# A change to a kernel

A Trainium2 kernel in raw Bass. Each change is traced through the code before it is run; then its result is given, and at the end why.

## The inputs

From the reference program:

~~~python
kernel_name = 'mk_adj_preln_d1_adj_r2_c952da'
_drawn_inputs = setup_inputs
def setup_inputs(seed: int=0):
    np.random.seed(seed)
    _w = jnp.asarray
    def _rec_inputs():
        import jax
        import jax.numpy as jnp
        _gk = jax.random.key(seed)
        x = -0.0001538 + 1 * jax.random.normal(jax.random.fold_in(_gk, 1), (128, 128, 384), jnp.float32)
        _a = jax.random.bernoulli(jax.random.fold_in(_gk, 2), 0.03125, (128, 128, 128))
        _a = jnp.logical_or(_a, jnp.swapaxes(_a, -1, -2))
        _a = jnp.logical_or(_a, jnp.eye(128, dtype=bool))
        _af = _a.astype(jnp.float32)
        _af = _af * jax.random.uniform(jax.random.fold_in(_gk, 3), (128, 128, 128), jnp.float32, 0.05, 0.999992)
        adj = _af
        return (x, adj)
    x, adj = _rec_inputs()
    def _L0_gnn_setup():
        import jax, jax.numpy as jnp
        import numpy as np
        B, N, D, H = (8, 512, 384, 12)
        HD = D // H
        def _split_heads(x):
            b, n, _ = x.shape
            return x.reshape(b, n, H, HD).transpose(0, 2, 1, 3)
        key = jax.random.key(seed)
        ks = jax.random.split(key, 10)
        input_graph = jax.random.normal(ks[0], (B, N, D), dtype=jnp.float32)
        u = jax.random.uniform(ks[1], (B, N, N), dtype=jnp.float32)
        keep = jax.random.uniform(ks[2], (B, N, N)) < 0.15
        adj = jnp.where(keep, u, 0.0)
        s = 1.0 / np.sqrt(D)
        Wq = jax.random.normal(ks[3], (D, D), dtype=jnp.float32) * s
        bq = jnp.zeros((D,), dtype=jnp.float32)
        Wk = jax.random.normal(ks[4], (D, D), dtype=jnp.float32) * s
        bk = jnp.zeros((D,), dtype=jnp.float32)
        Wv = jax.random.normal(ks[5], (D, D), dtype=jnp.float32) * s
        bv = jnp.zeros((D,), dtype=jnp.float32)
        beta = jnp.asarray(0.1, dtype=jnp.float32)
        return {'input_graph': input_graph, 'adj': adj, 'Wq': Wq, 'bq': bq, 'Wk': Wk, 'bk': bk, 'Wv': Wv, 'bv': bv, 'beta': beta}
    _L0_gnn_all = _L0_gnn_setup()
    _L0_gnn_in = {k: v for k, v in _L0_gnn_all.items() if k in ('Wq', 'bq', 'Wk', 'bk', 'Wv', 'bv', 'beta')}
    del _L0_gnn_all
    return {'x': x, 'adj': adj, 'L0_gnn_Wq': _L0_gnn_in['Wq'], 'L0_gnn_bq': _L0_gnn_in['bq'], 'L0_gnn_Wk': _L0_gnn_in['Wk'], 'L0_gnn_bk': _L0_gnn_in['bk'], 'L0_gnn_Wv': _L0_gnn_in['Wv'], 'L0_gnn_bv': _L0_gnn_in['bv'], 'L0_gnn_beta': _L0_gnn_in['beta']}
def setup_inputs(seed=0):
    import zlib
    import numpy as np
    out = dict(_drawn_inputs(seed))
    spreads = {'L0_gnn_bq': (0.0, 0.744), 'L0_gnn_bk': (0.0, 0.8), 'L0_gnn_bv': (0.0, 0.1)}
    factors = {}
    for name, (base, spread) in spreads.items():
        noise = np.random.default_rng([zlib.crc32(name.encode()), seed]).standard_normal(out[name].shape)
        drawn = base * np.exp(spread * noise) if base else spread * noise
        out[name] = jnp.asarray(drawn.astype(out[name].dtype))
    for name, factor in factors.items():
        out[name] = (out[name] * factor).astype(out[name].dtype)
    return out
~~~

## The kernel

This version passes the check below. Parts that the changes do not touch are left out, as marked.

~~~python
from contextlib import ExitStack
import concourse.bass as bass
from concourse import mybir
F32 = mybir.dt.float32
F32R = mybir.dt.float32r
BF16 = mybir.dt.bfloat16
FP16 = mybir.dt.float16
I32 = mybir.dt.int32
ALU = mybir.AluOpType
ACT = mybir.ActivationFunctionType
AX = mybir.AxisListType
HEADS = 12
EPS = 1e-5
MASKED = -9000000000000000.0
EXPONENT = 0x7F800000
SHRINK = 4.0
BINADE = 1 << 23
def graph_attention_kernel(nc, x, adj, wq, bq, wk, bk, wv, bv, beta, out):
    GRAPHS, N, D = x.shape
    P = 128
    HD = D // HEADS
    HPC = P // HD
    CH = D // P
    G = 4
    STEPS = GRAPHS // G
    TOK = G * N
    SLOTS = G * CH
    CHUNKS = STEPS * SLOTS
    LAG = CH
    SCALE = float(HD) ** -0.5
    VW = HD + 1
    BLOCKS = {"q": (0, 1, 0), "k": (0, 0, 1)}
    STACK = 3 * HD
    assert N == P and TOK == 512 and HPC * N == 512
    UNITS = ([("q", c) for c in range(CH)] + [("k", c) for c in range(CH)] + [("v", j) for j in range(G)])
    NB = len(UNITS)
    QK = 2 * CH
    PARTS = ((0, 0), (1, 0), (0, 1))
    MMS = CH * len(PARTS)
    ATOMS = []
    for o, (kind, n) in enumerate(UNITS):
        ATOMS += [(o, m, D if kind == "v" else TOK) for m in range(MMS)]
    TOTAL = sum(a[2] for a in ATOMS)
    PIECES = [[] for _ in range(SLOTS)]
# ... lines 45 to 52 left out
    PB = 3
    def bank_of(s, o):
        return (NB * s + o) % PB
    XB = 4
    ENDED = [[o for o, a, b in PIECES[u] if b == MMS] for u in range(SLOTS)]
    x_v = x.rearrange("(s j) t d -> s t j d", j=G)
    adj_v = adj.rearrange("(s j) q k -> s q j k", j=G)
    out_v = out.rearrange("(s j) t d -> s j t d", j=G)
    with ExitStack() as ctx:
        def sb(name, shape, dt):
            return ctx.enter_context(nc.sbuf_tensor(name, shape, dt))
        def sem(name):
            return ctx.enter_context(nc.semaphore(name))
# ... lines 66 to 68 left out
        b_row = sb("b_row", [P, 2, D], F32)
        bound = sb("bound", [P, 2, D], F32)
        gap = sb("gap", [P, 2, D], I32)
        b_scaled = sb("b_scaled", [P, 2, D], F32)
        bias_qk = sb("bias_qk", [P, 2, CH], F32)
        v_bound = sb("v_bound", [P, HEADS], F32)
        v_scale = sb("v_scale", [P, HEADS], F32)
        bv_row = sb("bv_row", [P, D], F32)
        beta_col = sb("beta_col", [P, 1], F32)
        half = sb("half", [P, G], F32)
        xs = sb("xs", [P, XB, G, D], F32)
        adjs = sb("adjs", [P, G, N], F32)
        mask = sb("mask", [P, 2, G, N], F32)
# ... lines 82 to 93 left out
        kT = sb("kT", [P, 2, CH, TOK], FP16)
        q_st = sb("q_st", [P, 2, HPC, CH, TOK], FP16)
        k_st = sb("k_st", [P, 2, HPC, CH, TOK], FP16)
        w_raw = (k_st[:].rearrange("p a i c t -> p (a i c t)").bitcast(F32)[:, 0:CH * 3 * D]
                 .rearrange("p (c n) -> p c n", c=CH))
        w_sq = (q_st[:].rearrange("p a i c t -> p (a i c t)").bitcast(BF16)[:, 0:CH * 3 * D]
                .rearrange("p (n c d) -> p n c d", n=3, c=CH))
        v_f = sb("v_f", [P, 2, D], F32)
        v1 = sb("v1", [P, 2, G, HEADS, VW], FP16)
# ... lines 103 to 108 left out
        on = sb("on", [P, 2, D], F32)
        ps_s = ctx.enter_context(nc.psum_tensor("ps_s", [P, 512], F32))
        ps_t = [ctx.enter_context(nc.psum_tensor(f"ps_t{b}", [P, 512], F32)) for b in range(2)]
        ps_p = [ctx.enter_context(nc.psum_tensor(f"ps_p{b}", [P, 512], F32)) for b in range(PB)]
        ps_o = [ctx.enter_context(nc.psum_tensor(f"ps_o{b}", [P, 512], F32)) for b in range(2)]
        ps_n = [ps_o[0], ps_o[1], ps_t[0]]
        ps_b = [ps_s, ps_t[1]]
        ps_h = ps_p
        w_in = [sem(f"w_in{n}") for n in range(3)]
        b_in = sem("b_in")
        bv_in = sem("bv_in")
        beta_in = sem("beta_in")
        x_in = [sem(f"x_in{b}") for b in range(XB)]
        adj_in = sem("adj_in")
        q_in = sem("q_in")
        k_in = sem("k_in")
        stored = [sem(f"stored{b}") for b in range(2)]
        consts_set = sem("consts_set")
        ident_zeroed = sem("ident_zeroed")
        w_squared = sem("w_squared")
        w_summed = sem("w_summed")
        qk_scaling = sem("qk_scaling")
        v_scaling = sem("v_scaling")
        b_scaled_done = sem("b_scaled_done")
        b_turned = sem("b_turned")
        bias_set = sem("bias_set")
        wq_scaled = sem("wq_scaled")
        wk_scaled = sem("wk_scaled")
        wv_scaled = sem("wv_scaled")
        w_high = sem("w_high")
        w_low = sem("w_low")
        stats_done = sem("stats_done")
        var_done = sem("var_done")
        eps_added = sem("eps_added")
        rstd_done = sem("rstd_done")
        shift_done = sem("shift_done")
        normed = sem("normed")
        mask_parts = sem("mask_parts")
        mask_done = sem("mask_done")
# ... lines 148 to 170 left out
        def wait(eng, s, value):
            if value > 0:
                eng.wait_ge(s, value)
        def run_steps(step):
            for s in range(STEPS + 1):
                step(s, s % 2)
# ... lines 177 to 183 left out
        def rows_of(row):
            return row.rearrange("(o d) -> o d", o=1).broadcast_to([P, D])
        W_COLS = [slice(n * D, (n + 1) * D) for n in range(3)]
        def heads_first(row):
            return row.rearrange("p (i e) -> p e i", i=HPC)
        def dims_first(row):
            return row.rearrange("p (e i) -> p e i", i=HPC)
        block = ctx.enter_context(nc.Block())
        @block.sync
        def _(sp):
            for n, src in enumerate((wq, wk, wv)):
                sp.dma_start(w_raw[:, :, W_COLS[n]], src.rearrange("(c p) n -> p c n", p=P)).then_inc(w_in[n], 16)
                if n == 0:
                    for i, row in enumerate((bq, bk)):
                        sp.dma_start(b_row[:, i, :], rows_of(row)).then_inc(b_in, 16)
            sp.dma_start(bv_row[:], rows_of(bv)).then_inc(bv_in, 16)
            sp.dma_start(beta_col[:], beta.broadcast_to([P, 1])).then_inc(beta_in, 16)
            sp.dma_start(adjs[:], adj_v[0]).then_inc(adj_in, 16)
            for s in range(1, XB - 1):
                sp.dma_start(xs[:, s], x_v[s]).then_inc(x_in[s], 16)
            def spread(s, par, kind, c):
                n, src, dst, landed = (0, qT, q_st, q_in) if kind == "q" else (1, kT, k_st, k_in)
                wait(sp, scores_done, SLOTS * (s - 1))
                sp.nop(nofuse=True)
                sp.wait_ge(qk_low, QK * s + CH * n + c + 1)
                sp.nop(nofuse=True)
                for b, part in enumerate(BLOCKS[kind]):
                    sp.dma_start(dst[HD * b:HD * (b + 1), par, :, c, :], src[:, part, c, :]).then_inc(landed, 16)
# ... lines 212 to 215 left out
            def turn_tokens(s, par, half):
                rows = slice(G // 2 * half, G // 2 * (half + 1))
                wait(sp, proj_done, NB * (s - 1))
                sp.nop(nofuse=True)
                sp.wait_ge(h_low, G * (s - 1) + G // 2 * (half + 1))
                sp.nop(nofuse=True)
                sp.dma_start_transpose(hT[:, par, rows].rearrange("p j a c t -> p (j a c) t"),
                                       h_parts[:, rows].rearrange("p j a d -> p (j a d)")).then_inc(hT_in, 16)
            def step(s, par):
                proj, attend = 0 <= s <= STEPS - 1, 1 <= s <= STEPS
                if 2 <= s <= STEPS:
                    store(s - 2, 1)
                ahead = s + XB - 1
                if ahead < STEPS:
                    wait(sp, xb_done, G * s)
                    wait(sp, normed, G * s)
                    sp.nop(nofuse=True)
# ... lines 233 to 265 left out
        def _(pool):
# ... lines 267 to 273 left out
            def rstd_of(s, par):
                wait(pool, var_done, G * (s + 1))
                wait(pool, normed, G * s)
                pool.nop(nofuse=True)
                pool.tensor_scalar(var_eps[:], mean_var[:, par, :, 1], SHRINK * SHRINK, SHRINK * SHRINK * EPS, ALU.mult,
                                   ALU.add).then_inc(eps_added, 1)
                pool.tensor_scalar(neg_mean[:], mean_var[:, par, :, 0], -1.0, None, ALU.mult).then_inc(eps_added, 1)
                pool.wait_ge(eps_added, 2 * (s + 1))
                pool.tensor_tensor(rstd[:], var_eps[:], half[:], ALU.pow).then_inc(rstd_done, 1)
                pool.wait_ge(rstd_done, s + 1)
                pool.tensor_tensor(shift[:], neg_mean[:], rstd[:], ALU.mult).then_inc(shift_done, 1)
            def split_tokens(s, j):
                pool.wait_ge(normed, G * s + j + 1)
                wait(pool, hT_in, 32 * (s - 1))
                pool.nop(nofuse=True)
                pool.tensor_copy(h_parts[:, j, 0], hn[:, j]).then_inc(h_high, 1)
                pool.wait_ge(h_high, G * (s - 1) + j + 1)
                pool.tensor_tensor(h_parts[:, j, 1], hn[:, j], h_parts[:, j, 0], ALU.subtract).then_inc(h_low, 1)
            def mask_of(s, par):
                pool.wait_ge(adj_in, 16 * (s + 1))
                wait(pool, biased_done, HPC * SLOTS * (s - 1))
                pool.nop(nofuse=True)
                wait(pool, mask_done, s)
                pool.tensor_scalar(mask[:, par], adjs[:], 0.0, MASKED, ALU.is_le, ALU.mult).then_inc(mask_parts, 1)
                pool.tensor_scalar(weighted[:], adjs[:], beta_col[:, 0:1], None, ALU.mult).then_inc(mask_parts, 1)
                pool.wait_ge(mask_parts, 2 * (s + 1))
                pool.tensor_tensor(mask[:, par], mask[:, par], weighted[:], ALU.add).then_inc(mask_done, 1)
            def add_bias(s, par, j):
                pool.wait_ge(x_in[s % XB], 16 * (s // XB + 1))
                wait(pool, added, G * (s - 2) + j + 1)
                pool.tensor_tensor(xb[:, par, j, :], xs[:, s % XB, j, :], bv_row[:], ALU.add).then_inc(xb_done, 1)
            def split_v(s, par, j):
                wait(pool, pv_done, SLOTS * (s - 2) + CH * (j + 1))
                pool.wait_ge(v_copied, G * s + j + 1)
                pool.nop(nofuse=True)
                v32 = v_f[:, j % 2].rearrange("p (h d) -> p h d", d=HD)
                pool.tensor_copy(v1[:, par, j, :, 0:HD], v32).then_inc(v_high, 1)
                pool.wait_ge(v_high, G * s + j + 1)
                pool.tensor_tensor(v2[:, par, j], v32, v1[:, par, j, :, 0:HD], ALU.subtract).then_inc(v_split, 1)
            def add_x(s, par, j):
                pool.wait_ge(scaled, G * s + j + 1)
                pool.wait_ge(xb_done, G * s + j + 1)
                pool.tensor_tensor(on[:, j % 2, :], on[:, j % 2, :], xb[:, par, j, :], ALU.add).then_inc(added, 1)
            def step(s, par):
                proj, attend = 0 <= s <= STEPS - 1, 1 <= s <= STEPS
                older = 2 <= s <= STEPS
                if 1 <= s <= STEPS:
                    split_v(s - 1, 1 - par, G - 1)
                if proj:
                    add_bias(s, par, 0)
                    add_bias(s, par, 1)
                if s == 0:
                    rstd_of(1, 1)
                if 0 <= s <= STEPS - 2:
                    split_tokens(s + 1, 0)
                    split_tokens(s + 1, 1)
                if older:
                    add_x(s - 2, par, 2)
                if 0 <= s <= STEPS - 2:
                    split_tokens(s + 1, 2)
                    split_tokens(s + 1, 3)
                if proj:
                    add_bias(s, par, 2)
                if older:
                    add_x(s - 2, par, 3)
                if proj:
                    add_bias(s, par, 3)
                    mask_of(s, par)
                if attend:
                    add_x(s - 1, 1 - par, 0)
                if proj:
                    split_v(s, par, 0)
                    split_v(s, par, 1)
                    split_v(s, par, 2)
                if s <= STEPS - 3:
                    rstd_of(s + 2, par)
                if attend:
                    add_x(s - 1, 1 - par, 1)
                if s == STEPS:
                    add_x(s - 1, 1 - par, 2)
                    add_x(s - 1, 1 - par, 3)
            rstd_of(0, 0)
            w_c = w_raw[:, :, W_COLS[1]]
            pool.wait_ge(w_squared, 2)
            pool.wait_ge(qk_scaling, 9)
            pool.tensor_tensor(w_c, w_c, gap[:, 1:2, :].bitcast(F32).broadcast_to([P, CH, D]),
                               ALU.mult).then_inc(wk_scaled, 1)
            pool.wait_ge(w_squared, 3)
            pool.wait_ge(v_scaling, 6)
            for c in range(CH):
                w_c = w_raw[:, c, W_COLS[2]].rearrange("p (h d) -> p h d", d=HD)
                pool.tensor_tensor(w_c, w_c, v_scale[:].rearrange("p (h o) -> p h o", o=1).broadcast_to([P, HEADS, HD]),
                                   ALU.mult).then_inc(wv_scaled, 1)
            for par in range(2):
                for j in range(G):
                    pool.tensor_copy(v1[:, par, j, :, HD], v_scale[:]).then_inc(consts_set, 1)
            pool.wait_ge(bv_in, 16)
            pool.wait_ge(beta_in, 16)
            run_steps(step)
        @block.tensor
        def _(pe):
# ... lines 375 to 389 left out
            def project(s, par, o, first, end):
                kind, n = UNITS[o]
                bank = ps_p[bank_of(s, o)]
                if first == 0:
                    bank_free(s, o)
                if first == 0 and n == 0 and s == 0:
                    pe.wait_ge(w_low, CH * (("q", "k", "v").index(kind) + 1))
                for m in range(first, end):
                    c, (a, b) = m // len(PARTS), PARTS[m % len(PARTS)]
                    if o == 0 and s == 0 and m % len(PARTS) == 0:
                        pe.wait_ge(first_low, c + 1)
                    if o == 0 and m == 0 and s >= 1:
                        pe.wait_ge(hT_in, 32 * s)
                    if kind == "v":
                        dst, stationary, moving = bank[:, 0:D], hT[:, par, n, a, c, :], w[:, b, c, 2 * D:3 * D]
# ... lines 405 to 441 left out
            def step(s, par):
                proj = 0 <= s <= STEPS - 1
                for u in range(SLOTS + (LAG + 3 if s == STEPS else 0)):
                    scored, turning, valued = (chunk(s, par, u, behind) for behind in (0, 1, 3))
                    if scored:
                        scores(*scored, (u - LAG) % 2)
                    if valued:
                        values_of(*valued, (u - LAG - 3) % 2)
                    if turning:
                        turn_probs(turning[0], (u - LAG - 1) % 2)
                    if proj:
                        for o, first, end in PIECES[u]:
                            project(s, par, o, first, end)
            pe.wait_ge(consts_set, 3)
            for n in range(3):
                pe.wait_ge(w_squared, n + 1)
                for c in range(CH):
                    mm = pe.matmul(ps_n[n][:, 0:D], ones[:], w_sq[:, n, c, :], start=c == 0, stop=c == CH - 1)
                mm.then_inc(w_summed, 1)
            for c in range(CH):
                turn_first(ps_h[c], c)
            for n in range(2):
                pe.wait_ge(b_scaled_done, n + 1)
                for c in range(CH):
                    mm = pe.transpose(ps_b[n][:, c * P:(c + 1) * P], b_scaled[:, n, c * P:(c + 1) * P], ident[:])
                mm.then_inc(b_turned, 1)
            run_steps(step)
        @block.scalar
        def _(act):
            act.dma_start(xs[:, 0], x_v[0]).then_inc(x_in[0], 16)
            def exps(n, odd):
                wait(act, turned, n - 1)
                for i in range(HPC):
                    act.wait_ge(biased_done, HPC * n + i + 1)
                    act.activation(probs[:, odd, i, :], biased[:, odd, i, :], ACT.Exp,
                                   bias=neg_max[:, odd, i:i + 1], scale=-1.0).then_inc(exp_done, 1)
# ... lines 478 to 481 left out
            def normalise(s, par, j):
                act.wait_ge(shift_done, s + 1)
                if s == 1:
                    act.wait_ge(h_turned, CH)
                wait(act, h_low, G * (s - 2) + j + 1)
                act.activation(hn[:, j, :], xs[:, s % XB, j, :], ACT.Relu, bias=shift[:, j:j + 1],
                               scale=rstd[:, j:j + 1]).then_inc(normed, 1)
# ... lines 489 to 505 left out
            def step(s, par):
                proj, ahead = 0 <= s <= STEPS - 1, 0 <= s <= STEPS - 2
                for u in range(SLOTS + (LAG + 1 if s == STEPS else 0)):
                    scored, turning = (chunk(s, par, u, behind) for behind in range(2))
                    if scored:
                        exps(scored[0], (u - LAG) % 2)
                    if turning:
                        p_high(turning[0], (u - LAG - 1) % 2)
                    if proj:
                        for o in ENDED[u]:
                            high_part(s, par, o)
                    first = 3 if s == 0 else 1
                    if ahead and first <= u < first + G:
                        normalise(s + 1, 1 - par, u - first)
            for n in range(3):
                act.wait_ge(w_in[n], 16)
                act.activation(w_sq[:, n], w_raw[:, :, W_COLS[n]], ACT.Square).then_inc(w_squared, 1)
            for j in range(G):
                normalise(0, 0, j)
            def weights_high(n, ready, count):
                act.wait_ge(ready, count)
                for c in range(CH):
                    out, raw = w[:, 0, c, W_COLS[n]], w_raw[:, c, W_COLS[n]]
                    if n < 2:
                        out, raw = dims_first(out), heads_first(raw)
                    act.activation(out, raw, ACT.Copy, scale=SHRINK).then_inc(w_high, 1)
            weights_high(0, wq_scaled, 1)
            for c in range(CH):
                first_high_part(ps_h[c], c)
            weights_high(1, wk_scaled, 1)
            weights_high(2, wv_scaled, CH)
            act.wait_ge(bias_set, 2)
            run_steps(step)
        @block.vector
        def _(dve):
            def moments(s, j):
                dve.wait_ge(x_in[s % XB], 16 * (s // XB + 1))
                wait(dve, var_done, G * (s - 1) + j + 1)
                dve.bn_stats(stats[:, j, :], xs[:, s % XB, j, :]).then_inc(stats_done, 1)
            def variance(s, par, j):
                wait(dve, rstd_done, s - 1)
                dve.wait_ge(stats_done, G * s + j + 1)
                dve.nop(nofuse=True)
                dve.bn_aggr(mean_var[:, par, j, :], stats[:, j, :]).then_inc(var_done, 1)
            def first_low_part(bank, c):
                dve.wait_ge(first_high, c + 1)
                dve.tensor_tensor(hT[:, 0, :, 1, c, :], bank[:].rearrange("p (j t) -> p j t", t=N),
                                  hT[:, 0, :, 0, c, :], ALU.subtract).then_inc(first_low, 1)
# ... lines 554 to 574 left out
            def p_low(n, odd):
                dve.wait_ge(p_high_done, n + 1)
                dve.tensor_tensor(pT[:, odd, 1], ps_t[odd][:].rearrange("p (h q) -> p h q", q=N), pT[:, odd, 0],
                                  ALU.subtract).then_inc(p_low_done, 1)
            def stats_in(s, u):
                if s == 0:
                    if u in (2, 3):
                        return [(1, 2 * (u - 2)), (1, 2 * (u - 2) + 1)]
                    return [(2, 2 * (u - 8)), (2, 2 * (u - 8) + 1)] if u in (8, 9) else []
                at = {0: 0, 1: 1, 9: 2, 10: 3}
                return [(s + 2, at[u])] if s <= STEPS - 3 and u in at else []
# ... lines 586 to 591 left out
            def scale_out(g, j):
                dve.wait_ge(inverted, G * g + j + 1)
                wait(dve, stored[j % 2], 16 * (G // 2 * g + j // 2))
                dve.tensor_tensor(on[:, j % 2, :].rearrange("p (h d) -> p h d", d=HD), outputs(j)[:, :, 0:HD],
                                  inv_sum[:, j % 2, :].rearrange("p (h o) -> p h o", o=1).broadcast_to([P, HEADS, HD]),
                                  ALU.mult).then_inc(scaled, 1)
            def step(s, par):
                proj, ahead = 0 <= s <= STEPS - 1, 0 <= s <= STEPS - 2
                for u in range(SLOTS + (LAG + 3 if s == STEPS else 0)):
                    scored, turned_late, valued = (chunk(s, par, u, behind) for behind in (0, 2, 3))
                    ended = valued is not None and valued[3] % CH == CH - 1
                    if scored:
                        bias_scores(*scored, (u - LAG) % 2)
# ... lines 605 to 616 left out
            for j in range(G):
                moments(0, j)
                variance(0, 0, j)
            dve.wait_ge(b_in, 16 * 2)
            dve.scalar_tensor_tensor(out=bound[:, 0, :], in0=b_row[:, 0, :], scalar=SCALE * SCALE, in1=b_row[:, 0, :],
                                     op0=ALU.mult, op1=ALU.mult).then_inc(qk_scaling, 1)
            dve.tensor_tensor(bound[:, 1, :], b_row[:, 1, :], b_row[:, 1, :], ALU.mult).then_inc(qk_scaling, 1)
            for n, scale in enumerate((D * SCALE * SCALE, float(D))):
                dve.wait_ge(w_summed, n + 1)
                dve.wait_ge(qk_scaling, n + 1)
                dve.scalar_tensor_tensor(out=bound[:, n, :], in0=ps_n[n][:, 0:D], scalar=scale, in1=bound[:, n, :],
                                         op0=ALU.mult, op1=ALU.add).then_inc(qk_scaling, 1)
            dve.wait_ge(qk_scaling, 4)
            dve.tensor_scalar(gap[:], bound[:].bitcast(I32), EXPONENT, None, ALU.bitwise_and).then_inc(qk_scaling, 1)
            dve.wait_ge(qk_scaling, 5)
            dve.tensor_tensor(gap[:, 0, :], gap[:, 1, :], gap[:, 0, :], ALU.subtract).then_inc(qk_scaling, 1)
            dve.wait_ge(qk_scaling, 6)
            dve.tensor_scalar(gap[:, 1, :], gap[:, 0, :], 2, -BINADE, ALU.arith_shift_right,
                              ALU.bitwise_and).then_inc(qk_scaling, 1)
            dve.wait_ge(qk_scaling, 7)
            dve.tensor_scalar(gap[:, 0, :], gap[:, 1, :], float(127 * BINADE), None, ALU.add).then_inc(qk_scaling, 1)
            dve.wait_ge(qk_scaling, 8)
            dve.tensor_scalar(gap[:, 1, :], gap[:, 0, :], -1.0, float(254 * BINADE), ALU.mult, ALU.add).then_inc(qk_scaling, 1)
            w_c = w_raw[:, :, W_COLS[0]]
            dve.scalar_tensor_tensor(out=w_c, in0=w_c, scalar=SCALE,
                                     in1=gap[:, 0:1, :].bitcast(F32).broadcast_to([P, CH, D]), op0=ALU.mult,
                                     op1=ALU.mult).then_inc(wq_scaled, 1)
            dve.scalar_tensor_tensor(out=dims_first(b_scaled[:, 0, :]), in0=heads_first(b_row[:, 0, :]), scalar=SCALE,
                                     in1=heads_first(gap[:, 0, :].bitcast(F32)), op0=ALU.mult,
                                     op1=ALU.mult).then_inc(b_scaled_done, 1)
            dve.wait_ge(qk_scaling, 9)
            dve.tensor_tensor(dims_first(b_scaled[:, 1, :]), heads_first(b_row[:, 1, :]),
                              heads_first(gap[:, 1, :].bitcast(F32)), ALU.mult).then_inc(b_scaled_done, 1)
            def weights_low(n):
                for c in range(CH):
                    low, raw, high = w[:, 1, c, W_COLS[n]], w_raw[:, c, W_COLS[n]], w[:, 0, c, W_COLS[n]]
                    if n < 2:
                        low, raw, high = dims_first(low), heads_first(raw), dims_first(high)
                    dve.wait_ge(w_high, CH * n + c + 1)
                    dve.scalar_tensor_tensor(out=low, in0=raw, scalar=SHRINK, in1=high, op0=ALU.mult,
                                             op1=ALU.subtract).then_inc(w_low, 1)
            first_low_part(ps_h[0], 0)
            weights_low(0)
            for c in range(1, CH):
                first_low_part(ps_h[c], c)
            for n in range(2):
                dve.wait_ge(b_turned, n + 1)
                dve.tensor_copy(bias_qk[:, n, :], ps_b[n][:, 0:D].rearrange("p (c r) -> p c r", r=P)[:, :, 0]).then_inc(bias_set, 1)
            dve.wait_ge(w_summed, 3)
            dve.tensor_reduce(v_bound[:], ps_n[2][:, 0:D].rearrange("p (h d) -> p h d", d=HD), AX.X,
                              ALU.max).then_inc(v_scaling, 1)
            v_bits, scale_bits = v_bound[:].bitcast(I32), v_scale[:].bitcast(I32)
            dve.wait_ge(v_scaling, 1)
            dve.tensor_scalar(scale_bits, v_bits, EXPONENT, None, ALU.bitwise_and).then_inc(v_scaling, 1)
            dve.wait_ge(v_scaling, 2)
            dve.tensor_scalar(v_bits, scale_bits, -1.0, float(147 * BINADE), ALU.mult, ALU.add).then_inc(v_scaling, 1)
            dve.wait_ge(v_scaling, 3)
            dve.tensor_scalar(scale_bits, v_bits, 1, -BINADE, ALU.arith_shift_right, ALU.bitwise_and).then_inc(v_scaling, 1)
            dve.wait_ge(v_scaling, 4)
            dve.tensor_scalar(v_bits, scale_bits, float(127 * BINADE), None, ALU.add).then_inc(v_scaling, 1)
            dve.wait_ge(v_scaling, 5)
            dve.tensor_scalar(v_scale[:], v_bound[:], 2.0 ** -14, 2.0 ** 15, ALU.max, ALU.min).then_inc(v_scaling, 1)
            weights_low(1)
            weights_low(2)
            dve.wait_ge(bias_set, 2)
            run_steps(step)
_INS = ["x", "adj", "L0_gnn_Wq", "L0_gnn_bq", "L0_gnn_Wk", "L0_gnn_bk", "L0_gnn_Wv", "L0_gnn_bv", "L0_gnn_beta"]
def kernel(**inputs):
# ... lines 685 to 689 left out
    for name in _INS:
# ... lines 691 to 694 left out
        args.append(nc.dram_tensor(f"in_{name}", a.shape, mybir.dt.from_np(a.dtype), kind="ExternalInput").ap())
    shape = arrays["in_x"].shape
    args.append(nc.dram_tensor("out", shape, F32, kind="ExternalOutput").ap())
# ... lines 698 to 700 left out
~~~

## The check

Each version is built for the chip and then run in the instruction-level simulator with its race detector on. The run must end, and the outputs must be finite and agree with the reference within bounds. A version can fail by a data race, a semaphore race, a deadlock, NaN or inf, wrong values, a read of memory that it has not written, or a refusal by the build. The simulator fills memory that was never written with NaN and refuses most reads of bytes that still belong to an earlier tile.

## Change 1, to the kernel above

~~~diff
--- before.py
+++ after.py
@@ -54,6 +54,8 @@
     def bank_of(s, o):
         return (NB * s + o) % PB
     XB = 4
+    def x_landed(s):
+        return 16 * (s // XB + 1) + (16 if s % XB == 0 else 0)
     ENDED = [[o for o, a, b in PIECES[u] if b == MMS] for u in range(SLOTS)]
     x_v = x.rearrange("(s j) t d -> s t j d", j=G)
     adj_v = adj.rearrange("(s j) q k -> s q j k", j=G)
@@ -94,9 +96,9 @@
         kT = sb("kT", [P, 2, CH, TOK], FP16)
         q_st = sb("q_st", [P, 2, HPC, CH, TOK], FP16)
         k_st = sb("k_st", [P, 2, HPC, CH, TOK], FP16)
-        w_raw = (k_st[:].rearrange("p a i c t -> p (a i c t)").bitcast(F32)[:, 0:CH * 3 * D]
+        w_raw = (k_st[:].rearrange("p a i c t -> p (a i c t)").bitcast(F32)[:, HPC * CH * TOK - CH * 3 * D:]
                  .rearrange("p (c n) -> p c n", c=CH))
-        w_sq = (q_st[:].rearrange("p a i c t -> p (a i c t)").bitcast(BF16)[:, 0:CH * 3 * D]
+        w_sq = (q_st[:].rearrange("p a i c t -> p (a i c t)").bitcast(BF16)[:, 2 * HPC * CH * TOK - CH * 3 * D:]
                 .rearrange("p (n c d) -> p n c d", n=3, c=CH))
         v_f = sb("v_f", [P, 2, D], F32)
         v1 = sb("v1", [P, 2, G, HEADS, VW], FP16)
@@ -129,7 +131,9 @@
         w_summed = sem("w_summed")
         qk_scaling = sem("qk_scaling")
         v_scaling = sem("v_scaling")
+        b_squared = sem("b_squared")
         b_scaled_done = sem("b_scaled_done")
+        first_masked = sem("first_masked")
         b_turned = sem("b_turned")
         bias_set = sem("bias_set")
         wq_scaled = sem("wq_scaled")
@@ -137,6 +141,7 @@
         wv_scaled = sem("wv_scaled")
         w_high = sem("w_high")
         w_low = sem("w_low")
+        wk_low = sem("wk_low")
         stats_done = sem("stats_done")
         var_done = sem("var_done")
         eps_added = sem("eps_added")
@@ -191,15 +196,17 @@
         block = ctx.enter_context(nc.Block())
         @block.sync
         def _(sp):
-            for n, src in enumerate((wq, wk, wv)):
+            sp.dma_start(xs[:, 0, 0:G // 2], x_v[0][:, 0:G // 2]).then_inc(x_in[0], 16)
+            for n, src in ((1, wk), (0, wq)):
                 sp.dma_start(w_raw[:, :, W_COLS[n]], src.rearrange("(c p) n -> p c n", p=P)).then_inc(w_in[n], 16)
-                if n == 0:
-                    for i, row in enumerate((bq, bk)):
-                        sp.dma_start(b_row[:, i, :], rows_of(row)).then_inc(b_in, 16)
+            for i, row in enumerate((bq, bk)):
+                sp.dma_start(b_row[:, i, :], rows_of(row)).then_inc(b_in, 16)
+            sp.dma_start(xs[:, 1], x_v[1]).then_inc(x_in[1], 16)
+            sp.dma_start(w_raw[:, :, W_COLS[2]], wv.rearrange("(c p) n -> p c n", p=P)).then_inc(w_in[2], 16)
             sp.dma_start(bv_row[:], rows_of(bv)).then_inc(bv_in, 16)
             sp.dma_start(beta_col[:], beta.broadcast_to([P, 1])).then_inc(beta_in, 16)
             sp.dma_start(adjs[:], adj_v[0]).then_inc(adj_in, 16)
-            for s in range(1, XB - 1):
+            for s in range(2, XB - 1):
                 sp.dma_start(xs[:, s], x_v[s]).then_inc(x_in[s], 16)
             def spread(s, par, kind, c):
                 n, src, dst, landed = (0, qT, q_st, q_in) if kind == "q" else (1, kT, k_st, k_in)
@@ -221,7 +228,22 @@
                 sp.nop(nofuse=True)
                 sp.dma_start_transpose(hT[:, par, rows].rearrange("p j a c t -> p (j a c) t"),
                                        h_parts[:, rows].rearrange("p j a d -> p (j a d)")).then_inc(hT_in, 16)
+            def first_step():
+                sp.dma_start(xs[:, XB - 1], x_v[XB - 1]).then_inc(x_in[XB - 1], 16)
+                for c in range(CH):
+                    spread(0, 0, "q", c)
+                spread(0, 0, "k", 0)
+                turn_tokens(1, 1, 0)
+                spread(0, 0, "k", 1)
+                spread(0, 0, "k", 2)
+                turn_tokens(1, 1, 1)
+                sp.wait_ge(mask_done, 1)
+                sp.nop(nofuse=True)
+                sp.dma_start(adjs[:], adj_v[1]).then_inc(adj_in, 16)
             def step(s, par):
+                if s == 0:
+                    first_step()
+                    return
                 proj, attend = 0 <= s <= STEPS - 1, 1 <= s <= STEPS
                 if 2 <= s <= STEPS:
                     store(s - 2, 1)
@@ -296,10 +318,10 @@
                 wait(pool, mask_done, s)
                 pool.tensor_scalar(mask[:, par], adjs[:], 0.0, MASKED, ALU.is_le, ALU.mult).then_inc(mask_parts, 1)
                 pool.tensor_scalar(weighted[:], adjs[:], beta_col[:, 0:1], None, ALU.mult).then_inc(mask_parts, 1)
-                pool.wait_ge(mask_parts, 2 * (s + 1))
+                pool.wait_ge(mask_parts, 2 * s)
                 pool.tensor_tensor(mask[:, par], mask[:, par], weighted[:], ALU.add).then_inc(mask_done, 1)
             def add_bias(s, par, j):
-                pool.wait_ge(x_in[s % XB], 16 * (s // XB + 1))
+                pool.wait_ge(x_in[s % XB], x_landed(s))
                 wait(pool, added, G * (s - 2) + j + 1)
                 pool.tensor_tensor(xb[:, par, j, :], xs[:, s % XB, j, :], bv_row[:], ALU.add).then_inc(xb_done, 1)
             def split_v(s, par, j):
@@ -319,17 +341,18 @@
                 older = 2 <= s <= STEPS
                 if 1 <= s <= STEPS:
                     split_v(s - 1, 1 - par, G - 1)
+                if s == 0:
+                    for j in range(G - 1):
+                        split_v(0, 0, j)
                 if proj:
                     add_bias(s, par, 0)
                     add_bias(s, par, 1)
-                if s == 0:
-                    rstd_of(1, 1)
-                if 0 <= s <= STEPS - 2:
+                if 1 <= s <= STEPS - 2:
                     split_tokens(s + 1, 0)
                     split_tokens(s + 1, 1)
                 if older:
                     add_x(s - 2, par, 2)
-                if 0 <= s <= STEPS - 2:
+                if 1 <= s <= STEPS - 2:
                     split_tokens(s + 1, 2)
                     split_tokens(s + 1, 3)
                 if proj:
@@ -338,10 +361,11 @@
                     add_x(s - 2, par, 3)
                 if proj:
                     add_bias(s, par, 3)
+                if 1 <= s <= STEPS - 1:
                     mask_of(s, par)
                 if attend:
                     add_x(s - 1, 1 - par, 0)
-                if proj:
+                if 1 <= s <= STEPS - 1:
                     split_v(s, par, 0)
                     split_v(s, par, 1)
                     split_v(s, par, 2)
@@ -353,17 +377,20 @@
                     add_x(s - 1, 1 - par, 2)
                     add_x(s - 1, 1 - par, 3)
             rstd_of(0, 0)
-            w_c = w_raw[:, :, W_COLS[1]]
-            pool.wait_ge(w_squared, 2)
-            pool.wait_ge(qk_scaling, 9)
-            pool.tensor_tensor(w_c, w_c, gap[:, 1:2, :].bitcast(F32).broadcast_to([P, CH, D]),
-                               ALU.mult).then_inc(wk_scaled, 1)
-            pool.wait_ge(w_squared, 3)
+            pool.wait_ge(w_squared, CH)
+            pool.wait_ge(qk_scaling, 8)
+            for c in range(CH):
+                w_c = w_raw[:, c, W_COLS[1]]
+                pool.tensor_tensor(w_c, w_c, gap[:, 1, :].bitcast(F32), ALU.mult).then_inc(wk_scaled, 1)
+            for c in range(CH):
+                low, raw, high = w[:, 1, c, W_COLS[1]], w_raw[:, c, W_COLS[1]], w[:, 0, c, W_COLS[1]]
+                pool.wait_ge(w_high, CH + c + 1)
+                pool.wait_ge(wk_scaled, c + 1)
+                pool.tensor_tensor(dims_first(low), heads_first(raw), dims_first(high), ALU.subtract).then_inc(wk_low, 1)
+            rstd_of(1, 1)
+            for j in range(G):
+                split_tokens(1, j)
             pool.wait_ge(v_scaling, 6)
-            for c in range(CH):
-                w_c = w_raw[:, c, W_COLS[2]].rearrange("p (h d) -> p h d", d=HD)
-                pool.tensor_tensor(w_c, w_c, v_scale[:].rearrange("p (h o) -> p h o", o=1).broadcast_to([P, HEADS, HD]),
-                                   ALU.mult).then_inc(wv_scaled, 1)
             for par in range(2):
                 for j in range(G):
                     pool.tensor_copy(v1[:, par, j, :, HD], v_scale[:]).then_inc(consts_set, 1)
@@ -392,11 +419,14 @@
                 bank = ps_p[bank_of(s, o)]
                 if first == 0:
                     bank_free(s, o)
-                if first == 0 and n == 0 and s == 0:
-                    pe.wait_ge(w_low, CH * (("q", "k", "v").index(kind) + 1))
+                if first == 0 and n == 0 and s == 0 and kind == "k":
+                    pe.wait_ge(wk_low, CH)
+                if first == 0 and n == 0 and s == 0 and kind == "v":
+                    pe.wait_ge(w_low, 2 * CH)
                 for m in range(first, end):
                     c, (a, b) = m // len(PARTS), PARTS[m % len(PARTS)]
                     if o == 0 and s == 0 and m % len(PARTS) == 0:
+                        pe.wait_ge(w_low, c + 1)
                         pe.wait_ge(first_low, c + 1)
                     if o == 0 and m == 0 and s >= 1:
                         pe.wait_ge(hT_in, 32 * s)
@@ -452,12 +482,16 @@
                     if proj:
                         for o, first, end in PIECES[u]:
                             project(s, par, o, first, end)
-            pe.wait_ge(consts_set, 3)
-            for n in range(3):
-                pe.wait_ge(w_squared, n + 1)
+                        if s == 0 and u == 0:
+                            sum_squares(2, 2 * CH)
+            def sum_squares(n, squared):
                 for c in range(CH):
+                    pe.wait_ge(w_squared, squared + c + 1)
                     mm = pe.matmul(ps_n[n][:, 0:D], ones[:], w_sq[:, n, c, :], start=c == 0, stop=c == CH - 1)
                 mm.then_inc(w_summed, 1)
+            pe.wait_ge(consts_set, 3)
+            sum_squares(1, 0)
+            sum_squares(0, CH)
             for c in range(CH):
                 turn_first(ps_h[c], c)
             for n in range(2):
@@ -468,7 +502,7 @@
             run_steps(step)
         @block.scalar
         def _(act):
-            act.dma_start(xs[:, 0], x_v[0]).then_inc(x_in[0], 16)
+            act.dma_start(xs[:, 0, G // 2:], x_v[0][:, G // 2:]).then_inc(x_in[0], 16)
             def exps(n, odd):
                 wait(act, turned, n - 1)
                 for i in range(HPC):
@@ -514,32 +548,43 @@
                     if proj:
                         for o in ENDED[u]:
                             high_part(s, par, o)
-                    first = 3 if s == 0 else 1
+                    if s == 0 and u == 6:
+                        for c in range(CH):
+                            act.wait_ge(wv_scaled, c + 1)
+                            weight_high(2, c)
+                    first = 2 if s == 0 else 1
                     if ahead and first <= u < first + G:
                         normalise(s + 1, 1 - par, u - first)
-            for n in range(3):
+            def square(n):
                 act.wait_ge(w_in[n], 16)
-                act.activation(w_sq[:, n], w_raw[:, :, W_COLS[n]], ACT.Square).then_inc(w_squared, 1)
+                for c in range(CH):
+                    act.activation(w_sq[:, n, c], w_raw[:, c, W_COLS[n]], ACT.Square).then_inc(w_squared, 1)
+            def weight_high(n, c):
+                out, raw = w[:, 0, c, W_COLS[n]], w_raw[:, c, W_COLS[n]]
+                if n < 2:
+                    out, raw = dims_first(out), heads_first(raw)
+                act.activation(out, raw, ACT.Copy, scale=1.0 if n == 1 else SHRINK).then_inc(w_high, 1)
+            square(1)
+            square(0)
+            act.wait_ge(b_in, 16 * 2)
+            for i, scale in enumerate((SCALE, 1.0)):
+                act.activation(bound[:, i, :], b_row[:, i, :], ACT.Square, scale=scale).then_inc(b_squared, 1)
             for j in range(G):
                 normalise(0, 0, j)
-            def weights_high(n, ready, count):
-                act.wait_ge(ready, count)
-                for c in range(CH):
-                    out, raw = w[:, 0, c, W_COLS[n]], w_raw[:, c, W_COLS[n]]
-                    if n < 2:
-                        out, raw = dims_first(out), heads_first(raw)
-                    act.activation(out, raw, ACT.Copy, scale=SHRINK).then_inc(w_high, 1)
-            weights_high(0, wq_scaled, 1)
             for c in range(CH):
+                act.wait_ge(wq_scaled, c + 1)
+                weight_high(0, c)
                 first_high_part(ps_h[c], c)
-            weights_high(1, wk_scaled, 1)
-            weights_high(2, wv_scaled, CH)
+            square(2)
+            for c in range(CH):
+                act.wait_ge(wk_scaled, c + 1)
+                weight_high(1, c)
             act.wait_ge(bias_set, 2)
             run_steps(step)
         @block.vector
         def _(dve):
             def moments(s, j):
-                dve.wait_ge(x_in[s % XB], 16 * (s // XB + 1))
+                dve.wait_ge(x_in[s % XB], x_landed(s))
                 wait(dve, var_done, G * (s - 1) + j + 1)
                 dve.bn_stats(stats[:, j, :], xs[:, s % XB, j, :]).then_inc(stats_done, 1)
             def variance(s, par, j):
@@ -578,8 +623,8 @@
                                   ALU.subtract).then_inc(p_low_done, 1)
             def stats_in(s, u):
                 if s == 0:
-                    if u in (2, 3):
-                        return [(1, 2 * (u - 2)), (1, 2 * (u - 2) + 1)]
+                    if u in (0, 1):
+                        return [(1, 2 * u), (1, 2 * u + 1)]
                     return [(2, 2 * (u - 8)), (2, 2 * (u - 8) + 1)] if u in (8, 9) else []
                 at = {0: 0, 1: 1, 9: 2, 10: 3}
                 return [(s + 2, at[u])] if s <= STEPS - 3 and u in at else []
@@ -595,9 +640,50 @@
                 dve.tensor_tensor(on[:, j % 2, :].rearrange("p (h d) -> p h d", d=HD), outputs(j)[:, :, 0:HD],
                                   inv_sum[:, j % 2, :].rearrange("p (h o) -> p h o", o=1).broadcast_to([P, HEADS, HD]),
                                   ALU.mult).then_inc(scaled, 1)
+            def weight_low(n, c):
+                low, raw, high = w[:, 1, c, W_COLS[n]], w_raw[:, c, W_COLS[n]], w[:, 0, c, W_COLS[n]]
+                if n < 2:
+                    low, raw, high = dims_first(low), heads_first(raw), dims_first(high)
+                dve.wait_ge(w_high, CH * n + c + 1)
+                dve.scalar_tensor_tensor(out=low, in0=raw, scalar=SHRINK, in1=high, op0=ALU.mult,
+                                         op1=ALU.subtract).then_inc(w_low, 1)
+            def scale_v():
+                dve.wait_ge(w_summed, 3)
+                dve.tensor_reduce(v_bound[:], ps_n[2][:, 0:D].rearrange("p (h d) -> p h d", d=HD), AX.X,
+                                  ALU.max).then_inc(v_scaling, 1)
+                v_bits, scale_bits = v_bound[:].bitcast(I32), v_scale[:].bitcast(I32)
+                dve.wait_ge(v_scaling, 1)
+                dve.tensor_scalar(scale_bits, v_bits, EXPONENT, None, ALU.bitwise_and).then_inc(v_scaling, 1)
+                dve.wait_ge(v_scaling, 2)
+                dve.tensor_scalar(v_bits, scale_bits, -1.0, float(147 * BINADE), ALU.mult, ALU.add).then_inc(v_scaling, 1)
+                dve.wait_ge(v_scaling, 3)
+                dve.tensor_scalar(scale_bits, v_bits, 1, -BINADE, ALU.arith_shift_right, ALU.bitwise_and).then_inc(v_scaling, 1)
+                dve.wait_ge(v_scaling, 4)
+                dve.tensor_scalar(v_bits, scale_bits, float(127 * BINADE), None, ALU.add).then_inc(v_scaling, 1)
+                dve.wait_ge(v_scaling, 5)
+                dve.tensor_scalar(v_scale[:], v_bound[:], 2.0 ** -14, 2.0 ** 15, ALU.max, ALU.min).then_inc(v_scaling, 1)
+                dve.wait_ge(v_scaling, 6)
+                for c in range(CH):
+                    w_c = w_raw[:, c, W_COLS[2]].rearrange("p (h d) -> p h d", d=HD)
+                    dve.tensor_tensor(w_c, w_c, v_scale[:].rearrange("p (h o) -> p h o", o=1).broadcast_to([P, HEADS, HD]),
+                                      ALU.mult).then_inc(wv_scaled, 1)
+            def first_mask():
+                dve.wait_ge(adj_in, 16)
+                dve.wait_ge(beta_in, 16)
+                dve.tensor_scalar(mask[:, 0], adjs[:], 0.0, MASKED, ALU.is_le, ALU.mult).then_inc(first_masked, 1)
+                dve.wait_ge(first_masked, 1)
+                dve.scalar_tensor_tensor(out=mask[:, 0], in0=adjs[:], scalar=beta_col[:, 0:1], in1=mask[:, 0],
+                                         op0=ALU.mult, op1=ALU.add).then_inc(mask_done, 1)
             def step(s, par):
                 proj, ahead = 0 <= s <= STEPS - 1, 0 <= s <= STEPS - 2
                 for u in range(SLOTS + (LAG + 3 if s == STEPS else 0)):
+                    if s == 0 and u == 3:
+                        scale_v()
+                    if s == 0 and u == 7:
+                        for c in range(CH):
+                            weight_low(2, c)
+                    if s == 0 and u == 10:
+                        first_mask()
                     scored, turned_late, valued = (chunk(s, par, u, behind) for behind in (0, 2, 3))
                     ended = valued is not None and valued[3] % CH == CH - 1
                     if scored:
@@ -617,67 +703,41 @@
             for j in range(G):
                 moments(0, j)
                 variance(0, 0, j)
-            dve.wait_ge(b_in, 16 * 2)
-            dve.scalar_tensor_tensor(out=bound[:, 0, :], in0=b_row[:, 0, :], scalar=SCALE * SCALE, in1=b_row[:, 0, :],
-                                     op0=ALU.mult, op1=ALU.mult).then_inc(qk_scaling, 1)
-            dve.tensor_tensor(bound[:, 1, :], b_row[:, 1, :], b_row[:, 1, :], ALU.mult).then_inc(qk_scaling, 1)
-            for n, scale in enumerate((D * SCALE * SCALE, float(D))):
-                dve.wait_ge(w_summed, n + 1)
-                dve.wait_ge(qk_scaling, n + 1)
+            dve.wait_ge(b_squared, 2)
+            for n, scale in ((1, float(D)), (0, D * SCALE * SCALE)):
+                dve.wait_ge(w_summed, 2 - n)
                 dve.scalar_tensor_tensor(out=bound[:, n, :], in0=ps_n[n][:, 0:D], scalar=scale, in1=bound[:, n, :],
                                          op0=ALU.mult, op1=ALU.add).then_inc(qk_scaling, 1)
-            dve.wait_ge(qk_scaling, 4)
-            dve.tensor_scalar(gap[:], bound[:].bitcast(I32), EXPONENT, None, ALU.bitwise_and).then_inc(qk_scaling, 1)
-            dve.wait_ge(qk_scaling, 5)
-            dve.tensor_tensor(gap[:, 0, :], gap[:, 1, :], gap[:, 0, :], ALU.subtract).then_inc(qk_scaling, 1)
-            dve.wait_ge(qk_scaling, 6)
+            dve.wait_ge(qk_scaling, 2)
+            dve.tensor_tensor(gap[:, 0, :], bound[:, 1, :].bitcast(I32), bound[:, 0, :].bitcast(I32),
+                              ALU.subtract).then_inc(qk_scaling, 1)
+            dve.wait_ge(qk_scaling, 3)
             dve.tensor_scalar(gap[:, 1, :], gap[:, 0, :], 2, -BINADE, ALU.arith_shift_right,
                               ALU.bitwise_and).then_inc(qk_scaling, 1)
-            dve.wait_ge(qk_scaling, 7)
+            dve.wait_ge(qk_scaling, 4)
             dve.tensor_scalar(gap[:, 0, :], gap[:, 1, :], float(127 * BINADE), None, ALU.add).then_inc(qk_scaling, 1)
-            dve.wait_ge(qk_scaling, 8)
-            dve.tensor_scalar(gap[:, 1, :], gap[:, 0, :], -1.0, float(254 * BINADE), ALU.mult, ALU.add).then_inc(qk_scaling, 1)
-            w_c = w_raw[:, :, W_COLS[0]]
-            dve.scalar_tensor_tensor(out=w_c, in0=w_c, scalar=SCALE,
-                                     in1=gap[:, 0:1, :].bitcast(F32).broadcast_to([P, CH, D]), op0=ALU.mult,
-                                     op1=ALU.mult).then_inc(wq_scaled, 1)
-            dve.scalar_tensor_tensor(out=dims_first(b_scaled[:, 0, :]), in0=heads_first(b_row[:, 0, :]), scalar=SCALE,
-                                     in1=heads_first(gap[:, 0, :].bitcast(F32)), op0=ALU.mult,
-                                     op1=ALU.mult).then_inc(b_scaled_done, 1)
-            dve.wait_ge(qk_scaling, 9)
-            dve.tensor_tensor(dims_first(b_scaled[:, 1, :]), heads_first(b_row[:, 1, :]),
-                              heads_first(gap[:, 1, :].bitcast(F32)), ALU.mult).then_inc(b_scaled_done, 1)
-            def weights_low(n):
-                for c in range(CH):
-                    low, raw, high = w[:, 1, c, W_COLS[n]], w_raw[:, c, W_COLS[n]], w[:, 0, c, W_COLS[n]]
-                    if n < 2:
-                        low, raw, high = dims_first(low), heads_first(raw), dims_first(high)
-                    dve.wait_ge(w_high, CH * n + c + 1)
-                    dve.scalar_tensor_tensor(out=low, in0=raw, scalar=SHRINK, in1=high, op0=ALU.mult,
-                                             op1=ALU.subtract).then_inc(w_low, 1)
-            first_low_part(ps_h[0], 0)
-            weights_low(0)
-            for c in range(1, CH):
+            dve.wait_ge(qk_scaling, 5)
+            def scale_q(c):
+                w_c = w_raw[:, c, W_COLS[0]]
+                dve.scalar_tensor_tensor(out=w_c, in0=w_c, scalar=SCALE, in1=gap[:, 0, :].bitcast(F32), op0=ALU.mult,
+                                         op1=ALU.mult).then_inc(wq_scaled, 1)
+            scale_q(0)
+            dve.tensor_scalar(gap[:, 1, :], gap[:, 0, :], -1.0, float((254 + 2) * BINADE), ALU.mult,
+                              ALU.add).then_inc(qk_scaling, 3)
+            scale_q(1)
+            scale_q(2)
+            for n, scale in enumerate((SCALE, 1.0 / SHRINK)):
+                if n == 1:
+                    dve.wait_ge(qk_scaling, 8)
+                dve.scalar_tensor_tensor(out=dims_first(b_scaled[:, n, :]), in0=heads_first(b_row[:, n, :]), scalar=scale,
+                                         in1=heads_first(gap[:, n, :].bitcast(F32)), op0=ALU.mult,
+                                         op1=ALU.mult).then_inc(b_scaled_done, 1)
+            for c in range(CH):
+                weight_low(0, c)
                 first_low_part(ps_h[c], c)
             for n in range(2):
                 dve.wait_ge(b_turned, n + 1)
                 dve.tensor_copy(bias_qk[:, n, :], ps_b[n][:, 0:D].rearrange("p (c r) -> p c r", r=P)[:, :, 0]).then_inc(bias_set, 1)
-            dve.wait_ge(w_summed, 3)
-            dve.tensor_reduce(v_bound[:], ps_n[2][:, 0:D].rearrange("p (h d) -> p h d", d=HD), AX.X,
-                              ALU.max).then_inc(v_scaling, 1)
-            v_bits, scale_bits = v_bound[:].bitcast(I32), v_scale[:].bitcast(I32)
-            dve.wait_ge(v_scaling, 1)
-            dve.tensor_scalar(scale_bits, v_bits, EXPONENT, None, ALU.bitwise_and).then_inc(v_scaling, 1)
-            dve.wait_ge(v_scaling, 2)
-            dve.tensor_scalar(v_bits, scale_bits, -1.0, float(147 * BINADE), ALU.mult, ALU.add).then_inc(v_scaling, 1)
-            dve.wait_ge(v_scaling, 3)
-            dve.tensor_scalar(scale_bits, v_bits, 1, -BINADE, ALU.arith_shift_right, ALU.bitwise_and).then_inc(v_scaling, 1)
-            dve.wait_ge(v_scaling, 4)
-            dve.tensor_scalar(v_bits, scale_bits, float(127 * BINADE), None, ALU.add).then_inc(v_scaling, 1)
-            dve.wait_ge(v_scaling, 5)
-            dve.tensor_scalar(v_scale[:], v_bound[:], 2.0 ** -14, 2.0 ** 15, ALU.max, ALU.min).then_inc(v_scaling, 1)
-            weights_low(1)
-            weights_low(2)
             dve.wait_ge(bias_set, 2)
             run_steps(step)
 _INS = ["x", "adj", "L0_gnn_Wq", "L0_gnn_bq", "L0_gnn_Wk", "L0_gnn_bk", "L0_gnn_Wv", "L0_gnn_bv", "L0_gnn_beta"]
~~~

### Trace

1. The hunks in diff order.
- `x_landed` is added, for `x_in`.
- `w_raw` and `w_sq` move to the tails of `k_st` and `q_st`.
- Semaphores `b_squared`, `first_masked` and `wk_low` are new.
- SP reorders its loads, splits `xs[:,0]` and gains `first_step`.
- `mask_of` waits `2 * s`.
- Pool step 0 is reordered. Pool's prologue scales wk, makes its low part, then runs `rstd_of(1, 1)` and `split_tokens(1, j)`.
- PE waits on `w_low` per chunk and on `wk_low`. `sum_squares(2, ...)` moves into step 0, on `ps_t[0]`.
- ACT squares per chunk and squares the biases. wv's high part moves to u=6.
- DVE shortens the gap chain (`qk_scaling`), scales wq per chunk, and runs `scale_v` at u=3, `weight_low(2)` at u=7 and `first_mask` at u=10.

2. `x_in[0]` now receives 16 from SP and 16 from ACT. `x_landed(0)` = 32, `x_landed(4)` = 48, `x_landed(1)` = 16, `x_landed(5)` = 32. The Trainium skill's DMA page warns that two transfers sharing a semaphore make partial counts meaningless. Here the first wait asks for all 32. The reload for s=4 follows `xb_done` 4 and `normed` 4, both past that wait. No smaller wait on it is printed.

3. New alias addresses. `k_st` holds 2·4·3·512 = 12288 fp16 = 6144 F32 per partition. `w_raw` takes 3456 of them, from 2688 to 6144; parity 1 starts at 3072. So 384 F32 fall into parity 0: `w_raw[:, 0, 0:384]`, exactly wq chunk 0, over `k_st[:, 0, 3, c=1 (second half) and c=2]`. `w_sq` takes BF16 8832 to 12288 of `q_st`, all in parity 1 (from 6144).

4. Can `spread(0, 0, "k", 1)` overwrite wq chunk 0 too early? It waits `qk_low` ≥ 5, meaning unit k1 is projected. PE's first unit waited `w_low` 1, after `weight_low(0, 0)`, the last reader; the square and ACT's copy precede that. Closed by `pe.wait_ge(w_low, c + 1)`.

5. Parity 1 is written by the spreads of s=1, behind PE's s=1 projections. On PE those come after v of s=0, which waited `w_low` 6, and after k, which waited `wk_low` 3. The `w_sq[2]` matmuls also precede them on PE. All readers are finished.

6. Loading order. `square(1)` waits `w_in[1]` and gives `w_squared` 1..3, `square(0)` 4..6, `square(2)` 7..9. PE waits 1..3 for n=1, 4..6 for n=0 and 7..9 for n=2. `w_summed` is then 1 for k, 2 for q, 3 for v; DVE's `2 - n` asks 1 for n=1 and 2 for n=0. DVE's in-place wq scaling thus follows `square(0)`. Pool's wk scaling waits `w_squared` 3, and wv's follows `w_summed` 3. The three match their reordered producers.

7. The `qk_scaling` chain: two bound updates make 2, subtract 3, shift 4, add 5, and the gap[:,1] writer adds 3 to give 8. No wait asks 6 or 7, and Pool and DVE wait 8. Is an increment of 3 legal? The skill says compute semaphores count by 1, yet the printed lines show no refusal; this stays a small doubt about the builder. `scale_q` and the gap[:,1] writer only read gap[:,0], so no hazard lies between them.

8. Arithmetic without the exponent mask. The Vector engine converts integers to fp32, so the difference of float bits is slightly rounded. `>> 2` and `& -BINADE` then leave a whole multiple of 2^23, so adding 127·2^23 is exact and gap[:,0] is a power of two. gap[:,1] = 256·2^23 − gap[:,0] is 4/gap0. wk therefore carries SHRINK itself: ACT copies with 1.0, and Pool subtracts high from raw. The k bias multiplies by `1.0 / SHRINK`, restoring 1/gap0. The bounds take (SCALE·b)² and b², as before. A different choice of power cancels between q and k.

9. High and low weight counts. `w_high`: wq 1..3, wk 4..6, wv 7..9. Pool waits `CH + c + 1` = 4..6; DVE waits 1..3 and 7..9. DVE's `w_low` reaches 3, then 6, and PE's v wait is `2 * CH` = 6. Every threshold is met by the intended writer.

10. Does the prologue lock? ACT's `square(2)` follows the three wq chunks; `weight_high(1, c)` then waits Pool's `wk_scaled`, which needs `w_squared` 3 and `qk_scaling` 8. Pool next needs `var_done` 8 for `rstd_of(1, 1)`: DVE gives it at u=0 and 1, after `bias_set`, which needs PE's transposes, issued before step 0. ACT's `normalise(1, j)` at u=2..5 follows. No cycle there.

11. Step 0. Work per slot is 41472/12 = 3456 columns, so q ends by u=3, k occupies u=4..7, and v starts at u=8 (the packing itself is left out). DVE's `scale_v` at u=3 needs `w_summed` 3, issued by PE after u=0. ACT at u=6 needs `wv_scaled`, from that `scale_v`. DVE at u=7 needs `w_high` 9, from that ACT step. PE's v at u=8 needs `w_low` 6. Each dependency points to an earlier slot; bank release lines are left out.

12. Pool in step 0 first waits `v_copied` 1..3, which come from v units needing neither `xb_done` nor the later Pool work. `v_scaling` 6 and `split_tokens(1, j)` are already past. `split_v(0, 0, 3)` stays in step 1. SP's `first_step` waits q, k, `h_low` 2 and 4, then `mask_done` 1, none produced after an SP action in the same step.

13. PSUM: `ps_n[2]` is `ps_t[0]`, while the open q group is in `ps_p`, another bank. The reduce of `ps_t[0]` is awaited through `v_scaling` before DVE goes on. The first probability transposes follow scores biased by DVE in step 1, so reader and next writer are ordered (the `turn_probs` lines are left out).

14. Mask. `first_mask` waits `adj_in` 16 and `beta_in`, gates its second instruction on `first_masked`, and raises `mask_done` to 1. Pool starts at s=1 with `mask_done` 1; its two parts give `mask_parts` 2 = 2·1, and at s=31 it is 62. The reload of `adjs` waits `mask_done` 1, after both readers.

15. Moved state. `rstd_of(1, 1)` rewrites `var_eps`, `neg_mean`, `rstd` and `shift` behind `normed` 4. `split_tokens(1, j)` needs only `normed` 5..8, and `hn` is protected by `h_turned` CH. `bound` and `b_row` are reached through `b_squared` 2, behind `b_in` 32. `v1`'s last column waits `v_scaling` 6 from DVE. The operands added on Pool are all in SBUF.

16. Weighing: no fault was found. The riskiest access is the step-0 k spread over wq chunk 0, closed by `pe.wait_ge(w_low, c + 1)` ahead of `qk_low`. The residual risk is in left-out lines and the increment of 3. The forecast is that the version passes.

Verdict before the run: it passes the check (chance of passing: 85 in 100).

### Result

The version passed the check.

## Why change 1 passed

A near version failed with a data race:

~~~text
RaceCondition: Single-core race (core 0)
WRITE(k_st) without proper synchronization with prior op READ(k_st) which is DVE instruction #49, but this WRITE is only synchronized with DVE instructions through #48. The current op is SDMA packets on HWDGE queue of SP (qSPDynamicHW) engines 0,1,2,3,4,5,6,7,8,9,10,11,12,13,14,15 (#21 on engine 0).
[cut]
~~~

From that version to this one:

~~~diff
--- before.py
+++ after.py
@@ -97,7 +97,7 @@
         q_st = sb("q_st", [P, 2, HPC, CH, TOK], FP16)
         k_st = sb("k_st", [P, 2, HPC, CH, TOK], FP16)
-        w_raw = (k_st[:].rearrange("p a i c t -> p (a i c t)").bitcast(F32)[:, 0:CH * 3 * D]
+        w_raw = (k_st[:].rearrange("p a i c t -> p (a i c t)").bitcast(F32)[:, HPC * CH * TOK - CH * 3 * D:]
                  .rearrange("p (c n) -> p c n", c=CH))
-        w_sq = (q_st[:].rearrange("p a i c t -> p (a i c t)").bitcast(BF16)[:, 0:CH * 3 * D]
+        w_sq = (q_st[:].rearrange("p a i c t -> p (a i c t)").bitcast(BF16)[:, 2 * HPC * CH * TOK - CH * 3 * D:]
                 .rearrange("p (n c d) -> p n c d", n=3, c=CH))
         v_f = sb("v_f", [P, 2, D], F32)
~~~

The risk is that `w_raw` lies inside `k_st`, whose step-0 half is filled by the spreads in `first_step`, while wv is now read late: `weight_low(2, c)` runs at `u == 7`. `k_st` is 6144 F32 per partition, each parity 3072.

With `[:, 0:CH * 3 * D]`, `w_raw` takes 0 to 3455, so parity 0 holds everything except wv chunk 2. `spread(0, 0, "k", 0)` waits only for `qk_low` 4 (and no scores at s=0), which says nothing about wv's last reads. The near version's message says this: a write of `k_st` by SP's DMA queue, ordered with DVE only through #48, against a read by DVE #49. The read is likely `weight_low(2, 0)`; the message does not name the line.

The line that keeps this version right is `[:, HPC * CH * TOK - CH * 3 * D:]`. It starts at 6144 − 3456 = 2688, so parity 0 holds only 384 F32, wq chunk 0, whose last reader precedes `pe.wait_ge(w_low, c + 1)`. Parity 1 is written in step 1, after PE has waited `w_low` 6 and `wk_low` 3. The rule, that a DMA's write needs synchronization with DVE's prior read of the same bytes, is in the message. The matching `w_sq` move was not blamed in the part of the message shown.

The trace in hindsight. The forecast was right. Steps 3 to 5 decided it: 6144 − 3456 = 2688 leaves exactly wq chunk 0 in parity 0, and its readers finish before `qk_low` 5 can be reached, which is the risk that the near version's race shows. Steps 4, 11, 12 and 13 rested partly on left-out lines (who raises `qk_low`, `PIECES`, `bank_free`, `high_part`, `turn_probs`), with the packing in step 11 worked out as 41472/12 = 3456 columns. The pass settles, for the builder and simulator only, step 7's doubt over an increment of 3; a chip was not run.

To carry over. When a change makes the last read of data staged in a reused buffer later, recompute which bytes each early DMA into that buffer covers, and check that the semaphore value that DMA waits for implies the last read of those bytes.
